# A change to a kernel

A Trainium2 kernel in raw Bass. Each change is traced through the code before it is run; then its result is given, and at the end why.

## The inputs

From the reference program:

~~~python
kernel_name = 'mk_prb_d2_jaxref_r8_1ea637'
~~~

The reference program's inputs, by name, type and shape:

~~~text
L0_attn_input_tensor: float32 [8, 512, 128]
L0_attn_in_proj_w: float32 [512, 128]
L0_attn_conv_w: float32 [256, 4]
L0_attn_conv_b: float32 [256]
L0_attn_x_proj_w: float32 [40, 256]
L0_attn_dt_proj_w: float32 [256, 8]
L0_attn_dt_proj_b: float32 [256]
L0_attn_A_log: float32 [256, 16]
L0_attn_D_skip: float32 [256]
L0_attn_out_proj_w: float32 [128, 256]
L0_attn_ln0_g: float32 [128]
L0_attn_ln0_b: float32 [128]
L0_attn_q_w: float32 [128, 128]
L0_attn_q_b: float32 [128]
L0_attn_k_w: float32 [128, 128]
L0_attn_k_b: float32 [128]
L0_attn_w_g: float32 [128, 1]
L0_attn_proj_w: float32 [128, 128]
L0_attn_proj_b: float32 [128]
L0_attn_fl_w: float32 [128, 128]
L0_attn_fl_b: float32 [128]
L0_attn_lni_g: float32 [128]
L0_attn_lni_b: float32 [128]
L0_attn_ln1_g: float32 [128]
L0_attn_ln1_b: float32 [128]
L0_attn_d1_w: float32 [512, 128]
L0_attn_d1_b: float32 [512]
L0_attn_d2_w: float32 [128, 512]
L0_attn_d2_b: float32 [128]
L0_attn_ln2_g: float32 [128]
L0_attn_ln2_b: float32 [128]
L0_ffn_W1: float32 [8, 128, 512]
L0_ffn_b1: float32 [8, 512]
L0_ffn_W2: float32 [8, 512, 128]
L0_ffn_b2: float32 [8, 128]
L0_ffn_Wr: float32 [128, 8]
L0_ffn_br: float32 [8]
L0_ffn_gamma: float32 [128]
L0_ffn_beta: float32 [128]
L1_attn_wq: float32 [1024, 128]
L1_attn_bq: float32 [1024]
L1_attn_wk: float32 [1024, 128]
L1_attn_bk: float32 [1024]
L1_attn_wv: float32 [1024, 128]
L1_attn_bv: float32 [1024]
L1_attn_wo: float32 [128, 1024]
L1_attn_bo: float32 [128]
L1_ffn_Wg: float32 [128, 8]
L1_ffn_bg: float32 [8]
L1_ffn_W1: float32 [8, 128, 512]
L1_ffn_W2: float32 [8, 512, 128]
L1_ffn_W3: float32 [8, 128, 512]
~~~

## The kernel

This version passes the check below. Parts that the changes do not touch are left out, as marked.

~~~python
from contextlib import ExitStack
import numpy as np
import concourse.bass as bass
from concourse import mybir
ALU = mybir.AluOpType
ACT = mybir.ActivationFunctionType
AX = mybir.AxisListType
F32 = mybir.dt.float32
BF16 = mybir.dt.bfloat16
U32 = mybir.dt.uint32
I32 = mybir.dt.int32
B, S, D = 8, 512, 128
P = 128
TILES = S // P
INNER = 2 * D
HALVES = INNER // P
STATES = 16
RANK = D // 16
TAPS = 4
PAD = TAPS - 1
HEADS, DK = 16, 64
PAIRS = HEADS // 2
EXPERTS = 8
HID = 4 * D
CHUNKS = HID // P
PICKS = 2
MOE_ROWS = P
MOE_TILES = (S * PICKS + EXPERTS * (MOE_ROWS - 1)) // MOE_ROWS
SLOTS = 3
# ... lines 30 to 42 left out
for _name, _n in (("in_res", INNER), ("x_bc", HALVES * 96), ("x_dt", HALVES * RANK),
                  ("out_proj", HALVES * D), ("q", D), ("k", D), ("proj", D), ("fl", D), ("d1", HID),
                  ("d2", CHUNKS * D), ("router", EXPERTS), ("gate", EXPERTS),
                  ("wq", HEADS * DK), ("wk", HEADS * DK),
                  ("wv", HEADS * DK), ("wo", PAIRS * D)):
    WEIGHTS[_name] = (sum(n for _, n in WEIGHTS.values()), _n)
N_WEIGHTS = sum(n for _, n in WEIGHTS.values())
class Signal:
    def __init__(self, ctx, nc, name, per, unit=1, lead=2):
        self.sem, self.per, self.unit, self.lead = ctx.enter_context(nc.semaphore(name)), per, unit, lead
    def at(self, b, k=None):
        k = self.per if k is None else k
        return b * (self.per * self.unit) + (self.lead * self.per + k) * self.unit
    def head_start(self, engine):
        engine.sem_inc(self.sem, self.lead * self.per * self.unit)
class Part:
    def __init__(self, signal, base, per):
        self.whole, self.sem, self.base, self.per = signal, signal.sem, base, per
    def at(self, b, k=None):
        return self.whole.at(b, self.base + (self.per if k is None else k))
# ... lines 63 to 68 stand in the diff
        self.centred, self.square, self.stats = centred, square, stats
        self.by_pe = Signal(ctx, nc, f"{name}_mean_var_spread", 3 if stats is not None else 1)
        self.s_mean, self.s_var, self.s_spread = (Part(self.by_pe, k, 1) for k in range(3))
        self.by_dve = Signal(ctx, nc, f"{name}_centred_root", 2 + ROOT_OPS if stats is not None else 1)
        self.s_centred, self.s_root = Part(self.by_dve, 0, 1), Part(self.by_dve, 1, 1 + ROOT_OPS)
        self.s_square = Signal(ctx, nc, f"{name}_square", 1)
def build(nc, xT, weights, vecs, conv_rows, dt_w, a_log, moe, experts,
          row_biases, cos, sin, identity, causal, row_of, in_u_w, outT):
    ctx = ExitStack()
    with ctx:
        def sb(name, shape, dt=F32):
            return ctx.enter_context(nc.sbuf_tensor(name, shape, dt))
        def signal(name, per=1, unit=1):
            return Signal(ctx, nc, name, per, unit)
        W = sb("W", [P, N_WEIGHTS])
        V_ = sb("V_", [P, N_VECS])
        def w(name, lo=0, n=P):
            at = WEIGHTS[name][0] + lo
            return W[:, at:at + n]
        def vec(name, k=0):
            at = VECS[name][0] + k
            return V_[:, at:at + 1]
# ... lines 91 to 93 left out
        MW = sb("MW", [P, SLOTS, MOE_COLS])
        XG = sb("XG", [P, MOE_TILES, D])
        XGT = sb("XGT", [P, MOE_TILES, MOE_ROWS])
# ... lines 97 to 115 left out
        avg = sb("avg", [P, P])
        ones = sb("ones", [P, P])
        wg_cols = sb("wg_cols", [P, P])
        X = sb("X", [P, S])
        XN = sb("XN", [P, PAD + S])
        xn = XN[:, PAD:PAD + S]
        US = sb("US", [P, HALVES, S])
        SR = sb("SR", [P, HALVES, S])
        DELTA = sb("DELTA", [P, HALVES, S])
        DU = sb("DU", [P, HALVES, S])
        DA = sb("DA", [P, 2, HALVES, S])
        D1 = sb("D1", [P, HALVES, S])
        HS = sb("HS", [P, HALVES, S])
        HC = sb("HC", [P, 2, HALVES, S])
        Y = sb("Y", [P, HALVES, S])
# ... lines 131 to 136 left out
        XNB = sb("XNB", [P, S])
        X2 = sb("X2", [P, S])
        XN2 = sb("XN2", [P, S])
        EW = sb("EW", [P, PICKS, EXPERT_COLS])
        REG = sb("REG", [P, 20, S])
        def reg(k):
            return REG[:, k, :]
        CX, CSQ, CR, H, QP, KP, Q, KN, LNI = (reg(k) for k in range(9))
# ... lines 145 to 151 stand in the diff
        PR = REG[:, 14:16, :]
        PT = REG[:, 16:18, :]
        O, OT = reg(18), reg(19)
        gate_s = sb("gate_s", [P, TILES, 64])
        YS, OUT = YG[:, 0, :, :], X3
        picked_rows = (XW, XTOK)
        HH = HC[:, :, :, :].rearrange("p a h s -> p (a h) s")
        ROT3 = sb("ROT3", [P, S])
        small = sb("small", [P, 64])
        stats = sb("stats", [P, 8, 3, 3 * TILES])
# ... lines 162 to 165 left out
        x_rows = nc.dram_tensor("x_rows", (MOE_TILES * MOE_ROWS, D), F32).ap()
        y_rows = nc.dram_tensor("y_rows", (MOE_TILES * MOE_ROWS, D), F32).ap()
        FB, FC, FM = (ctx.enter_context(nc.psum_tensor(n, [P, S], F32)) for n in ("FB", "FC", "FM"))
        G = [ctx.enter_context(nc.psum_tensor(f"G{k}", [P, S], F32)) for k in range(5)]
        n_loads, n_late = 16 * 10, 16 * 3
# ... lines 171 to 176 stand in the diff
        x_in = signal("x_in", 1, 16)
        xb_in = signal("xb_in", 1, 16)
        ew_in = [signal(f"ew_in{k}", 1, 16) for k in range(PICKS)]
        out_st = signal("out_st", 1, 16)
# ... lines 181 to 184 left out
        r_silu = signal("r_silu", 2)
        dt_mm, bc_mm = signal("dt_mm"), signal("bc_mm")
        dt_copy = signal("dt_copy")
        bc_split = signal("bc_split", 6)
        dp_mm = signal("dp_mm", 2)
        soft = signal("soft", 4)
        relu_d = signal("relu_d", 2)
# ... lines 192 to 203 left out
        m0_d = signal("m0_d")
# ... lines 205 to 209 left out
        qk_root = signal("qk_root", 2 + ROOT_OPS)
# ... lines 211 to 214 left out
        gu_d = signal("gu_d", 2 + ROOT_OPS + 1)
        g_act = signal("g_act")
        gk_d = signal("gk_d")
        proj_mm = signal("proj_mm")
        lni_d = signal("lni_d", 2)
# ... lines 220 to 226 stand in the diff
        l0a_d = signal("l0a_d", 3)
        xm_d = signal("xm_d", 2)
        lg_mm = signal("lg_mm")
        rt_d = signal("rt_d", 10)
# ... lines 231 to 234 left out
        e1_mm, e1_gelu = signal("e1_mm", PICKS * CHUNKS), signal("e1_gelu", PICKS * CHUNKS)
# ... lines 236 to 256 left out
        wo_mm = signal("wo_mm", PAIRS)
# ... lines 258 to 261 left out
        xtok_mm, xtok_c = signal("xtok_mm"), signal("xtok_c")
        pick_d = signal("pick_d", 3)
        rank_mm = signal("rank_mm")
        place_d = signal("place_d", 12)
        xw_d = signal("xw_d", PICKS)
        sc_in = Signal(ctx, nc, "sc_in", PICKS * TILES, 16, lead=0)
# ... lines 268 to 270 left out
        TURNS = -(-MOE_TILES // TILES)
        xt_mm, xt_copy = signal("xt_mm", TURNS), signal("xt_copy", TURNS)
        ug_mm = signal("ug_mm", MOE_TILES)
# ... lines 274 to 276 left out
        dn_mm = signal("dn_mm", MOE_TILES)
        yo_copy = signal("yo_copy", MOE_TILES)
        yo_st = [signal(f"yo_st{k}", MOE_TILES // SLOTS, 16) for k in range(SLOTS)]
        yg_in = Signal(ctx, nc, "yg_in", PICKS * TILES, 16, lead=0)
        ys_d = signal("ys_d")
# ... lines 282 to 291 stand in the diff
        g_stats = stats[:, 7, :, 0:1]
# ... lines 293 to 299 stand in the diff
                  gk_d, lni_d, hsm_d, m1_d, h2_d, m2_d, l0a_d, xm_d, rt_d, wb_d, yf_d, l0f_d, x2_d, xn2_d, rot_d,
                  nm_d, rec_d, o_d, x3_d, gt_d, pick_d, place_d, sx_d, hh_d, out_d] + [n.by_dve for n in norms]
        by_pool = [du_d, skip_y, y_add, y_gate, xnb_d, rope_d, xw_d, ys_d]
        by_sp = [x_in, xb_in, *ew_in, out_st, idx_rd, swap_in, tile_rd, *mw_in, xg_in, *yo_st]
# ... lines 304 to 311 left out
            PHASE_1 += [("t", u) for u in range(t_share(p), t_share(p + 1))]
            if p in X_AFTER:
                PHASE_1.append(("x", X_AFTER[p]))
# ... lines 315 to 321 stand in the diff
                ("mean_i", "b", FM, (ni.s_centred, 1)), ("ss", "b", FM, (qk_root, 2)),
# ... lines 323 to 333 stand in the diff
                ("up3", "b", FB, (e1_gelu, 4)), ("down0", "b", FM, (yf_d, 4)), ("up4", "b", FC, (e1_gelu, 5)),
                ("up5", "b", FB, (e1_gelu, 6)), ("up6", "b", FC, (e1_gelu, 7)), ("up7", "b", FB, (e1_gelu, 8)),
                ("down1", "b", FM, (yf_d, 5)), ("mean_f", "b", FB, (nf.s_centred, 1)), ("var_f", "b", FC, (nf.s_root, 1)),
                ("spread_f", "b", FB, (l0f_d, 1)), ("mean_n", "b", FC, (nx.s_centred, 1)),
                ("var_n", "b", FB, (nx.s_root, 1)), ("spread_n", "b", FC, (xn2_d, 1))):
            F_USES[key] = (of, bank, read)
        F_BANK = {key: bank for key, (of, bank, read) in F_USES.items()}
        n1.key, n0.key, ni.key, n_1.key, n_2.key, nf.key, nx.key = "x0i12fn"
# ... lines 342 to 350 left out
        RING = [G[0], G[1], FM]
        V_BANK = [G[2], G[3], G[0], FM]
# ... lines 353 to 496 left out
            sp.wait_ge(out_st.sem, out_st.at(B - 1))
        @block.tensor
        def _(pe):
# ... lines 500 to 506 stand in the diff
                    s = b if b is not None else f - 1
                    if F_BANK[key] is FM:
                        pe.wait_ge(p_exp.sem, p_exp.at(s - 1))
                    else:
                        pe.wait_ge(hc_mul.sem, hc_mul.at(s))
                else:
                    of, (read, k) = before
                    pe.wait_ge(read.sem, read.at(b if of == "b" else f, k))
                return F_BANK[key]
            def mean(n, of, b, f):
                out = bank("mean_" + n.key, b, f)
                pe.wait_ge(n.ready.sem, n.ready.at(of))
                pe.matmul(out[:, :], avg[:, :], n.x, start=True, stop=True).then_inc(n.s_mean.sem, 1)
            def token_sums(out, col, x, weights):
                for t in range(TILES):
                    mm = pe.matmul(out[:, col + t:col + t + 1], x[:, t * P:(t + 1) * P], weights[:, 0:1], start=True, stop=True)
                return mm
            def spread(out, columns, t0=0):
                for t in range(TILES):
                    mm = pe.matmul(out[:, t * P:(t + 1) * P], columns[:, t0 + t:t0 + t + 1].to_broadcast([P, P]), ident[:, :],
                                   start=True, stop=True)
                return mm
            def var(n, of, b, f):
                out = bank("var_" + n.key, b, f)
                pe.wait_ge(n.s_square.sem, n.s_square.at(of))
                token_sums(out, 0, n.square, avg).then_inc(n.s_var.sem, 1)
            def spread_root(n, of, b, f):
                out = bank("spread_" + n.key, b, f)
                pe.wait_ge(n.s_root.sem, n.s_root.at(of))
                spread(out, n.stats[:, 1, :]).then_inc(n.s_spread.sem, 1)
            def front_start(f, p, b):
# ... lines 538 to 543 left out
                elif p in (3, 4):
# ... lines 545 to 547 left out
                    for tap in range(TAPS):
                        mm = pe.matmul(out[:, :], conv_w[:, tap, h * P:(h + 1) * P], XN[:, tap:tap + S],
                                       start=tap == 0, stop=tap == TAPS - 1)
                    mm.then_inc(u_mm.sem, 1)
# ... lines 552 to 555 left out
                elif p == 7:
                    out = bank("bc", b, f)
                    pe.wait_ge(u_silu.sem, u_silu.at(f))
                    for h in range(HALVES):
                        mm = pe.matmul(out[0:96, :], w("x_bc", h * 96, 96), US[:, h, :], start=h == 0, stop=h == 1)
                    mm.then_inc(bc_mm.sem, 1)
                elif p == 8:
                    out = bank("dt", b, f)
                    for h in range(HALVES):
                        mm = pe.matmul(out[0:RANK, :], w("x_dt", h * RANK, RANK), US[:, h, :], start=h == 0, stop=h == 1)
                    mm.then_inc(dt_mm.sem, 1)
                elif p in (9, 10):
                    out = bank(f"dp{p - 9}", b, f)
                    pe.wait_ge(dt_copy.sem, dt_copy.at(f))
                    pe.matmul(out[:, :], dt_lhs[:, (p - 9) * P:(p - 8) * P], DT, start=True, stop=True).then_inc(dp_mm.sem, 1)
            def front_b(b, n, filtered=None):
                if n:
                    pe.wait_ge(db_mul.sem, db_mul.at(b, n))
                else:
                    pe.wait_ge(bc_split.sem, bc_split.at(b))
                    if filtered is not None:
                        pe.wait_ge(nx.s_root.sem, nx.s_root.at(filtered, 1))
                pe.matmul(FB[:, :], pick[:, n, :], S3[:, :], start=True, stop=True).then_inc(b_mm.sem, 1)
            def front_c(b, n, filtered=None):
# ... lines 580 to 583 left out
                pe.matmul(FC[:, :], pick[:, STATES + n, :], S3[:, :], start=True, stop=True).then_inc(c_mm.sem, 1)
            def filter_step(b, p, f):
                if p == -1:
                    out = bank("mamba", b, f)
                    pe.wait_ge(y_gate.sem, y_gate.at(b))
# ... lines 589 to 596 stand in the diff
                    pe.matmul(out[0:1, 16:16 + EXPERTS], small[:, 0:1], w("router", 0, EXPERTS), start=True, stop=True).then_inc(lg_mm.sem, 1)
                    var(n0, b, b, f)
                elif p == 2:
                    spread_root(n0, b, b, f)
                elif p == 3:
                    q_bank, k_bank = bank("q", b, f), bank("k", b, f)
                    pe.wait_ge(h_d.sem, h_d.at(b))
                    pe.matmul(q_bank[:, :], w("q"), H, start=True, stop=True).then_inc(q_mm.sem, 1)
                    pe.matmul(k_bank[:, :], w("k"), H, start=True, stop=True).then_inc(k_mm.sem, 1)
                    mean(ni, b, b, f)
                elif p == 4:
                    out = bank("ss", b, f)
# ... lines 609 to 611 left out
                    token_sums(out, TILES, M1, ones)
                    pe.wait_ge(ni.s_square.sem, ni.s_square.at(b))
                    token_sums(out, 2 * TILES, CSQ, avg).then_inc(qk_ss_mm.sem, 1)
                elif p == 5:
                    pe.wait_ge(qk_root.sem, qk_root.at(b))
                    for k, (key, done) in enumerate((("spread_q", qs_mm), ("spread_k", ks_mm), ("spread_i", is_mm))):
                        out = bank(key, b, f)
                        spread(out, qk_stats[:, 1, :], k * TILES).then_inc(done.sem, 1)
                elif p == 6:
                    out = bank("wb", b, f)
                    pe.wait_ge(rt_d.sem, rt_d.at(b, 10))
                    pe.matmul(out[:, 0:2], ones[0:1, :], small[0:1, 40:42], start=True, stop=True).then_inc(wb_mm.sem, 1)
                    out = bank("qw", b, f)
                    pe.wait_ge(q_gelu.sem, q_gelu.at(b))
                    pe.matmul(out[:, :], wg_cols[:, :], Q, start=True, stop=True).then_inc(qw_mm.sem, 1)
                elif p == 7:
                    out = bank("proj", b, f)
                    pe.wait_ge(gk_d.sem, gk_d.at(b))
                    pe.matmul(out[:, :], w("proj"), GK, start=True, stop=True).then_inc(proj_mm.sem, 1)
                elif p == 8:
# ... lines 632 to 639 stand in the diff
                    spread_root({11: n_1, 17: n_2, 25: nf, 28: nx}[p], b, b, f)
# ... lines 641 to 648 stand in the diff
                            pe.wait_ge(d1_gelu.sem, d1_gelu.at(b, c + 1))
                            pe.matmul(out[:, :], w("d2", c * D), F1[:, c, :], start=c == 0, stop=False)
                elif p == 14:
                    for c in range(2, CHUNKS):
                        pe.wait_ge(d1_gelu.sem, d1_gelu.at(b, c + 1))
                        mm = pe.matmul(F_BANK["d2"][:, :], w("d2", c * D), F1[:, c, :], start=False, stop=c == CHUNKS - 1)
                    mm.then_inc(d2_mm.sem, 1)
# ... lines 656 to 668 left out
            def expert_up(b, k, c0, f):
                pe.wait_ge(ew_in[k].sem, ew_in[k].at(b))
                for c in (c0, c0 + 1):
                    out = bank(f"up{k * CHUNKS + c}", b, f)
                    pe.matmul(out[:, :], EW[:, k, c * P:(c + 1) * P], XNB[:, :], start=True, stop=True).then_inc(e1_mm.sem, 1)
            def expert_down(b, k, c0, f):
                out = bank(f"down{k}", b, f) if c0 == 0 else F_BANK[f"down{k}"]
                for c in (c0, c0 + 1):
                    pe.wait_ge(e1_gelu.sem, e1_gelu.at(b, k * CHUNKS + c + 1))
                    mm = pe.matmul(out[:, :], EW[:, k, HID + c * D:HID + (c + 1) * D], F1[:, c, :],
                                   start=c == 0, stop=c == CHUNKS - 1)
                mm.then_inc(e2_mm.sem, 1)
            def turn_rows(b, g, bank):
                pe.wait_ge(xg_in.sem, xg_in.at(b))
                tiles = range(g * TILES, min((g + 1) * TILES, MOE_TILES))
                for k, i in enumerate(tiles):
                    mm = pe.transpose(bank[:, k * P:(k + 1) * P], XG[:, i, :], ident[:, :])
                mm.then_inc(xt_mm.sem, 1)
# ... lines 687 to 690 left out
            def up_gate(b, i):
# ... lines 692 to 696 left out
                for half in range(2):
                    for c in range(CHUNKS):
                        at = half * HID + c * P
                        mm = pe.matmul(G[g + half][:, c * P:(c + 1) * P], MW[:, i % SLOTS, at:at + P], XGT[:, i, :], start=True, stop=True)
                mm.then_inc(ug_mm.sem, 1)
            def down(b, i):
# ... lines 703 to 707 left out
                for c in range(CHUNKS):
                    mm = pe.matmul(G[4][:, 0:D], HH[:, i % 4, c * P:(c + 1) * P], MW[:, i % SLOTS, 2 * HID + c * D:2 * HID + (c + 1) * D],
                                   start=c == 0, stop=c == CHUNKS - 1, skip_group_check=True)
                mm.then_inc(dn_mm.sem, 1)
            def give_back(b, bank):
                pe.wait_ge(ys_d.sem, ys_d.at(b))
                for t in range(TILES):
                    mm = pe.transpose(bank[:, t * P:(t + 1) * P], YS[:, t, :], ident[:, :])
                mm.then_inc(yt_mm.sem, 1)
            def rank(b):
# ... lines 718 to 725 left out
                for t in range(TILES):
                    mm = pe.matmul(G[4][:, rows_at + width:rows_at + width + EXPERTS], ones_bf[:, :], picked[:, t * EXPERTS:(t + 1) * EXPERTS],
                                   start=t == 0, stop=t == TILES - 1, skip_group_check=True)
                mm.then_inc(rank_mm.sem, 1)
            def gate(b):
                pe.wait_ge(yo_copy.sem, yo_copy.at(b - 1))
                pe.wait_ge(xn2_d.sem, xn2_d.at(b))
                for t in range(TILES):
                    mm = pe.matmul(G[4][:, t * 8:(t + 1) * 8], XN2[:, t * P:(t + 1) * P], w("gate", 0, EXPERTS), start=True, stop=True)
# ... lines 735 to 743 left out
            def rows_out(b):
                n = 2 * TILES
                pe.wait_ge(v_copy.sem, v_copy.at(b, n + 1 - len(V_BANK)))
                for t in range(TILES):
                    mm = pe.transpose(V_BANK[n % len(V_BANK)][:, t * P:(t + 1) * P], XN2[:, t * P:(t + 1) * P], ident[:, :])
# ... lines 749 to 756 left out
            def project(b, m):
                j, name = m // 2, ("wq", "wk")[m % 2]
                bank = take(b, ("proj", m))
                pe.matmul(bank[:, :], w(name, j * P), XN2[:, :], start=True, stop=True).then_inc(pj_mm.sem, 1)
            def score(b, n):
# ... lines 762 to 764 left out
                bank = take(b, ("score", n))
# ... lines 766 to 770 left out
            def turn(b, n):
# ... lines 772 to 775 left out
                for c in range(t + 1):
                    mm = pe.transpose(G[2][:, c * P:(c + 1) * P], PR[:, n % 2, c * P:(c + 1) * P], ident[:, :])
                mm.then_inc(pt_mm.sem, 1)
            def weigh_values(b, n):
# ... lines 780 to 785 left out
                for c in range(t + 1):
                    mm = pe.matmul(G[3][:, col:col + DK], PT[:, n % 2, c * P:(c + 1) * P],
                                   V[:, c, j * P + h * DK:j * P + (h + 1) * DK], start=c == 0, stop=c == t)
                mm.then_inc(pv_mm.sem, 1)
            def turn_out(b, j):
                pe.wait_ge(o_d.sem, o_d.at(b, j + 1))
                bank = take(b, ("out", j))
                for t in range(TILES):
                    mm = pe.transpose(bank[:, t * P:(t + 1) * P], O[:, t * P:(t + 1) * P], ident[:, :])
# ... lines 795 to 851 left out
            def front(b):
                for p in range(12):
                    front_start(b, p, None)
                for n in range(STATES):
                    front_b(b, n)
# ... lines 857 to 863 stand in the diff
        @block.scalar
        def _(act):
            for s in by_act:
# ... lines 867 to 873 stand in the diff
            def front_start(f, p, b):
                if p == 0:
                    act.wait_ge(dp_mm.sem, dp_mm.at(f - 1))
                    square(n1, f)
                elif p in (3, 4):
# ... lines 879 to 882 left out
                    act.activation(US[:, h, :], F_BANK[f"u{h}"][:, :], ACT.Silu, bias=vec("conv_b", h)).then_inc(u_silu.sem, 1)
                elif p in (5, 6):
                    h = p - 5
                    act.wait_ge(r_mm.sem, r_mm.at(f, h + 1))
                    act.activation(SR[:, h, :], F_BANK[f"r{h}"][:, :], ACT.Silu).then_inc(r_silu.sem, 1)
                elif p in (9, 10):
# ... lines 889 to 892 left out
                    act.activation(D1[:, h, :], F_BANK[f"dp{h}"][:, :], ACT.Abs, bias=vec("dt_b", h)).then_inc(soft.sem, 1)
                    if h == 1:
                        act.wait_ge(soft.sem, soft.at(f, 2))
                        act.activation(D1[:, :, :], D1[:, :, :], ACT.Exp, scale=-1.0).then_inc(soft.sem, 1)
# ... lines 897 to 899 left out
            def front_step(b, n, halves=(0, 1)):
# ... lines 901 to 904 left out
                for h in halves:
                    act.activation(DA[:, n % 2, h, 1:S], DELTA[:, h, 1:S], ACT.Exp,
                                   scale=a_neg[:, h, n:n + 1]).then_inc(da_exp.sem, 1)
            def filter_step(b, p, f):
                if p == 0:
                    act.wait_ge(wo_mm.sem, wo_mm.at(b - 1))
                    square(n0, b)
                elif p == 3:
                    act.wait_ge(q_mm.sem, q_mm.at(b))
                    act.activation(TMP, F_BANK["q"][:, :], ACT.Square, bias=vec("q_b")).then_inc(qsq_d.sem, 1)
                    act.wait_ge(k_mm.sem, k_mm.at(b))
                    act.activation(M1, F_BANK["k"][:, :], ACT.Square, bias=vec("k_b")).then_inc(ksq_d.sem, 1)
# ... lines 917 to 928 left out
                    act.activation(YF, F_BANK["qw"][:, :], ACT.Square, accum_out=small[:, 43:44]).then_inc(g_act.sem, 1)
# ... lines 930 to 997 left out
            def copy_out(b, j):
                act.wait_ge(ot_mm.sem, ot_mm.at(b, j + 1))
                if j:
                    act.wait_ge(wo_mm.sem, wo_mm.at(b, j))
                act.activation(OT, ring_bank[("out", j)][:, :], ACT.Identity, bias=vec("bv", j)).then_inc(ot_copy.sem, 1)
# ... lines 1003 to 1038 left out
                    front_step(b, n)
            laps(act, front, phase_1, phase_2)
        @block.vector
        def _(dve):
            for s in by_dve:
                s.head_start(dve)
            dve.wait_ge(s_const, n_loads)
            dve.memset(avg[:, :], 1.0 / P).then_inc(s_made, 1)
            dve.memset(ones[:, :], 1.0).then_inc(s_made, 1)
            dve.memset(XN[:, 0:PAD], 0.0).then_inc(s_made, 1)
            dve.memset(DA[:, :, :, 0:1], 0.0).then_inc(s_made, 1)
            dve.tensor_copy(ident_bf[:, :], ident[:, :]).then_inc(s_made, 1)
            dve.tensor_copy(causal_bf[:, :], causal_f).then_inc(s_made, 1)
            dve.memset(ones_bf[:, :], 1.0).then_inc(s_made, 1)
            dve.tensor_scalar(lower_bf[:, :], causal_f, 0.0, None, ALU.is_lt).then_inc(s_made, 1)
            dve.memset(REG[:, 0:4, :], 0.0).then_inc(s_rows, 1)
            dve.tensor_copy(pick[:, :, :], row_of_sb[:, :].unsqueeze(2).to_broadcast([96, 2 * STATES, P])).then_inc(s_made, 1)
# ... lines 1056 to 1061 stand in the diff
                x, y, xyy = stats[:, 0, :], stats[:, 1, :], stats[:, 2, :]
                dve.wait_ge(done.sem, done.at(b, k))
                dve.tensor_scalar(y.bitcast(I32), x.bitcast(I32), -0.5, ROOT_GUESS, ALU.mult, ALU.add).then_inc(done.sem, 1)
                for step in range(ROOT_STEPS):
# ... lines 1066 to 1072 left out
            def centre(n, b):
                dve.wait_ge(n.s_mean.sem, n.s_mean.at(b))
                dve.tensor_tensor(n.centred, n.x, F_BANK["mean_" + n.key][:, :], ALU.subtract).then_inc(n.s_centred.sem, 1)
            def root(n, b):
                dve.wait_ge(n.s_var.sem, n.s_var.at(b))
                dve.tensor_scalar(n.stats[:, 0, :], F_BANK["var_" + n.key][:, 0:TILES], n.eps, None, ALU.add).then_inc(n.s_root.sem, 1)
                inverse_root(b, n.stats, n.s_root, 1)
            def affine(n, b, out, gain, bias, done):
                dve.wait_ge(n.s_spread.sem, n.s_spread.at(b))
                dve.scalar_tensor_tensor(out, n.centred, gain, F_BANK["spread_" + n.key][:, :], ALU.mult, ALU.mult).then_inc(done.sem, 1)
                dve.wait_ge(done.sem, done.at(b, 1))
                dve.tensor_scalar(out, out, bias, None, ALU.add).then_inc(done.sem, 1)
            def front_start(f, p, b):
# ... lines 1086 to 1091 left out
                elif p == 2:
                    dve.wait_ge(n1.s_spread.sem, n1.s_spread.at(f))
                    dve.tensor_tensor(xn, xn, F_BANK["spread_x"][:, :], ALU.mult).then_inc(xn_done.sem, 1)
                elif p == 7:
# ... lines 1096 to 1098 left out
                    dve.tensor_copy(S3[:, :], out[0:96, :]).then_inc(bc_split.sem, 1)
                    dve.wait_ge(bc_split.sem, bc_split.at(f, 1))
                    dve.tensor_tensor(R1, out[0:96, :], S3[:, :], ALU.subtract).then_inc(bc_split.sem, 1)
                    dve.wait_ge(bc_split.sem, bc_split.at(f, 2))
                    dve.tensor_copy(S3B[:, :], R1).then_inc(bc_split.sem, 1)
                    dve.wait_ge(bc_split.sem, bc_split.at(f, 3))
                    dve.tensor_tensor(R1[64:96, :], R1[64:96, :], S3B[64:96, :], ALU.subtract).then_inc(bc_split.sem, 1)
                    dve.tensor_copy(S3[32:64, :], S3B[32:64, :]).then_inc(bc_split.sem, 1)
                    dve.wait_ge(bc_split.sem, bc_split.at(f, 5))
                    dve.tensor_copy(S3[64:96, :], R1[64:96, :]).then_inc(bc_split.sem, 1)
                elif p == 8:
                    dve.wait_ge(bc_split.sem, bc_split.at(f))
                    dve.wait_ge(dt_mm.sem, dt_mm.at(f))
                    dve.tensor_copy(DT, F_BANK["dt"][0:RANK, :]).then_inc(dt_copy.sem, 1)
# ... lines 1113 to 1119 left out
            def softplus_relu(b, h):
                dve.wait_ge(soft.sem, soft.at(b, h + 1))
                dve.tensor_scalar(HS[:, h, :], F_BANK[f"dp{h}"][:, :], vec("dt_b", h), 0.0, ALU.add, ALU.max).then_inc(relu_d.sem, 1)
            def softplus(b):
# ... lines 1124 to 1128 left out
                dve.scalar_tensor_tensor(D1[:, :, :], DELTA[:, :, :], -1.0, D1[:, :, :], ALU.add, ALU.subtract).then_inc(wide_d.sem, 1)
            def softplus_sum(b):
                dve.wait_ge(wide_d.sem, wide_d.at(b, 2))
                dve.wait_ge(relu_d.sem, relu_d.at(b))
                dve.tensor_tensor(HS[:, :, :], HS[:, :, :], D1[:, :, :], ALU.subtract).then_inc(wide_d.sem, 1)
# ... lines 1134 to 1137 left out
            def front_step(b, n, part):
                if part == 0:
# ... lines 1140 to 1142 left out
                    dve.tensor_tensor(D1[:, :, :], DU[:, :, :], FB[:, :].unsqueeze(1).to_broadcast([P, HALVES, S]), ALU.mult).then_inc(db_mul.sem, 1)
# ... lines 1144 to 1148 left out
                else:
# ... lines 1150 to 1152 left out
                        dve.wait_ge(y_add.sem, y_add.at(b, n - 1))
                    elif n == 0:
                        dve.wait_ge(y_add.sem, y_add.at(b - 1))
                        dve.wait_ge(dn_mm.sem, dn_mm.at(b - 2))
# ... lines 1157 to 1169 stand in the diff
                elif p == 1:
                    root(n0, b)
                    dve.wait_ge(lg_mm.sem, lg_mm.at(b))
                    dve.tensor_tensor(small[0:1, 8:16], F_BANK["var_0"][0:1, 16:24], row_bias[0:1, 0:8], ALU.add).then_inc(rt_d.sem, 1)
                    dve.wait_ge(rt_d.sem, rt_d.at(b, 1))
                    dve.tensor_reduce(small[0:1, 4:5], small[0:1, 8:16], AX.X, ALU.max).then_inc(rt_d.sem, 1)
                    dve.wait_ge(rt_d.sem, rt_d.at(b, 2))
                    dve.tensor_scalar(small[0:1, 5:6], small[0:1, 4:5], -1.0, None, ALU.mult).then_inc(rt_d.sem, 1)
                elif p == 2:
                    affine(n0, b, H, vec("ln0_g"), vec("ln0_b"), h_d)
                elif p == 3:
                    dve.wait_ge(qsq_d.sem, qsq_d.at(b))
                    dve.tensor_scalar(QP, F_BANK["q"][:, :], vec("q_b"), None, ALU.add).then_inc(qp_d.sem, 1)
                    dve.wait_ge(ksq_d.sem, ksq_d.at(b))
                    dve.tensor_scalar(KP, F_BANK["k"][:, :], vec("k_b"), None, ALU.add).then_inc(kp_d.sem, 1)
                    centre(ni, b)
                    dve.wait_ge(rt_act.sem, rt_act.at(b, 1))
                    dve.reciprocal(small[0:1, 3:4], small[0:1, 6:7]).then_inc(rt_d.sem, 1)
                    dve.wait_ge(rt_d.sem, rt_d.at(b, 4))
                    dve.tensor_scalar(small[0:1, 48:56], small[0:1, 16:24], small[0:1, 3:4], None, ALU.mult).then_inc(rt_d.sem, 1)
# ... lines 1190 to 1192 left out
                    dve.max(small[0:1, 24:32], small[0:1, 48:56]).then_inc(rt_d.sem, 1)
                    dve.wait_ge(rt_d.sem, rt_d.at(b, 6))
                    dve.sem_inc(dve_passed, 1)
                    dve.max_index(pick_i[0:1, :], small[0:1, 24:32], small[0:1, 48:56]).then_inc(rt_d.sem, 1)
                    dve.tensor_scalar(small[0:1, 7:8], small[0:1, 24:25], -1.0, None, ALU.mult).then_inc(rt_d.sem, 1)
                elif p == 4:
                    dve.wait_ge(qk_ss_mm.sem, qk_ss_mm.at(b))
                    out = F_BANK["ss"]
                    dve.tensor_scalar(qk_stats[:, 0, 0:2 * TILES], out[:, 0:2 * TILES], TINY, None, ALU.max).then_inc(qk_root.sem, 1)
                    dve.tensor_scalar(qk_stats[:, 0, 2 * TILES:], out[:, 2 * TILES:3 * TILES], ni.eps, None, ALU.add).then_inc(qk_root.sem, 1)
                    inverse_root(b, qk_stats, qk_root, 2)
                    dve.wait_ge(rt_act.sem, rt_act.at(b, 2))
                    dve.reciprocal(small[0:1, 37:38], small[0:1, 36:37]).then_inc(rt_d.sem, 1)
                    dve.wait_ge(rt_d.sem, rt_d.at(b, 9))
                    dve.tensor_scalar(small[0:1, 40:42], small[0:1, 38:40], small[0:1, 37:38], None, ALU.mult).then_inc(rt_d.sem, 1)
                elif p == 5:
                    dve.wait_ge(qp_d.sem, qp_d.at(b))
                    dve.wait_ge(qs_mm.sem, qs_mm.at(b))
                    dve.tensor_tensor(CR, QP, F_BANK["spread_q"][:, :], ALU.mult).then_inc(qn_d.sem, 1)
                    dve.wait_ge(kp_d.sem, kp_d.at(b))
                    dve.wait_ge(ks_mm.sem, ks_mm.at(b))
                    dve.tensor_tensor(KN, KP, F_BANK["spread_k"][:, :], ALU.mult).then_inc(kn_d.sem, 1)
                    dve.wait_ge(is_mm.sem, is_mm.at(b))
                    dve.scalar_tensor_tensor(LNI, CX, vec("lni_g"), F_BANK["spread_i"][:, :], ALU.mult, ALU.mult).then_inc(lni_d.sem, 1)
                    dve.wait_ge(lni_d.sem, lni_d.at(b, 1))
                    dve.tensor_scalar(LNI, LNI, vec("lni_b"), None, ALU.add).then_inc(lni_d.sem, 1)
                elif p == 6:
# ... lines 1220 to 1226 stand in the diff
                    inverse_root(b, g_stats, gu_d, 2)
                    dve.wait_ge(gu_d.sem, gu_d.at(b, 2 + ROOT_OPS))
                    dve.tensor_scalar(small[:, 47:48], small[:, 42:43], float(D) ** -0.5, g_stats[:, 1, :], ALU.mult, ALU.mult).then_inc(gu_d.sem, 1)
                    dve.wait_ge(gu_d.sem, gu_d.at(b))
                    dve.wait_ge(kn_d.sem, kn_d.at(b))
                    dve.tensor_scalar(GK, KN, small[:, 47:48], None, ALU.mult).then_inc(gk_d.sem, 1)
                elif p == 7:
                    dve.wait_ge(lni_d.sem, lni_d.at(b))
                    dve.wait_ge(proj_mm.sem, proj_mm.at(b))
# ... lines 1236 to 1251 stand in the diff
                    dve.wait_ge(xb_in.sem, xb_in.at(b))
                    dve.wait_ge(l0a_d.sem, l0a_d.at(b, 2))
                    dve.tensor_tensor(L0A, L0A, XB, ALU.add).then_inc(l0a_d.sem, 1)
                    w0, w1 = small[:, 32:33], small[:, 33:34]
# ... lines 1256 to 1259 left out
                    dve.tensor_scalar(small[:, 34:35], EW[:, 0, at:at + 1], w0, None, ALU.mult).then_inc(yf_d.sem, 1)
                    dve.wait_ge(yf_d.sem, yf_d.at(b, 1))
                    dve.scalar_tensor_tensor(small[:, 35:36], EW[:, 1, at:at + 1], w1, small[:, 34:35], ALU.mult, ALU.add).then_inc(yf_d.sem, 1)
                    dve.wait_ge(yf_d.sem, yf_d.at(b, 2))
                    dve.tensor_scalar(YF, XNB[:, :], small[:, 35:36], None, ALU.add).then_inc(yf_d.sem, 1)
                elif p in (20, 22):
# ... lines 1266 to 1268 left out
                    dve.scalar_tensor_tensor(YF, F_BANK["down0"][:, :], small[:, 32 + k:33 + k], YF, ALU.mult, ALU.add).then_inc(yf_d.sem, 1)
                elif p == 25:
                    affine(nf, b, YF, vec("gamma"), vec("beta"), l0f_d)
# ... lines 1272 to 1274 left out
                elif p == 28:
                    dve.wait_ge(nx.s_spread.sem, nx.s_spread.at(b))
                    dve.tensor_tensor(XN2[:, :], nx.centred, F_BANK["spread_n"][:, :], ALU.mult).then_inc(xn2_d.sem, 1)
            def token_use(b, i, following):
# ... lines 1279 to 1281 left out
                if i >= 4:
                    dve.wait_ge(dn_mm.sem, dn_mm.at(b, i - 3))
# ... lines 1284 to 1287 left out
            def give_back(b, bank):
                dve.wait_ge(yt_mm.sem, yt_mm.at(b))
                dve.wait_ge(x3_d.sem, x3_d.at(b))
                dve.tensor_tensor(OUT[:, :], X3[:, :], bank[:, :], ALU.add).then_inc(out_d.sem, 1)
            def gate_top(b):
# ... lines 1293 to 1295 left out
                dve.tensor_tensor(gs[:, :, 0:8], G[4][:, 0:32].rearrange("p (t e) -> p t e", e=8),
                                  row_bias[:, 8:16].unsqueeze(1).to_broadcast([P, TILES, 8]), ALU.add).then_inc(gt_d.sem, 1)
# ... lines 1298 to 1389 left out
            def attention_end(b, following):
                dve.wait_ge(out_st.sem, out_st.at(b - 1))
                dve.wait_ge(wo_mm.sem, wo_mm.at(b))
                dve.scalar_tensor_tensor(X3[:, :], G[4][:, :], vec("bo"), X2[:, :], ALU.add, ALU.add).then_inc(x3_d.sem, 1)
# ... lines 1394 to 1427 left out
                        front_step(b, n, part)
            def late():
                dve.wait_ge(s_late, n_late)
# ... lines 1431 to 1437 stand in the diff
        @block.gpsimd
        def _(pool):
            for s in by_pool:
                s.head_start(pool)
            pool.wait_ge(s_const, n_loads)
            pool.tensor_tensor(conv_w[:, TAPS - 1, :], conv_w[:, TAPS - 1, :], in_u, ALU.mult).then_inc(s_made, 1)
            def front_skip(b):
# ... lines 1445 to 1447 left out
                for h in range(HALVES):
                    pool.tensor_scalar(Y[:, h, :], US[:, h, :], vec("D_skip", h), None, ALU.mult).then_inc(skip_y.sem, 1)
# ... lines 1450 to 1453 left out
            def front_copy(b):
# ... lines 1455 to 1457 left out
                pool.tensor_copy(XNB[:, :], xn).then_inc(xnb_d.sem, 1)
# ... lines 1459 to 1465 left out
            def front_end(b):
                pool.wait_ge(y_add.sem, y_add.at(b))
                pool.wait_ge(r_silu.sem, r_silu.at(b))
# ... lines 1469 to 1546 left out
def lay_out(inputs):
# ... lines 1548 to 1553 left out
    bc = x_w[:, RANK:]
# ... lines 1555 to 1605 left out
~~~

## The check

Each version is built for the chip and then run in the instruction-level simulator with its race detector on. The run must end, and the outputs must be finite and agree with the reference within bounds. A version can fail by a data race, a semaphore race, a deadlock, NaN or inf, wrong values, a read of memory that it has not written, or a refusal by the build. The simulator fills memory that was never written with NaN and refuses most reads of bytes that still belong to an earlier tile.

## Change 1, to the kernel above

~~~diff
--- before.py
+++ after.py
@@ -63,6 +63,14 @@
 ROOT_STEPS = 3
 ROOT_OPS = 1 + 3 * ROOT_STEPS
 ROOT_GUESS = float(0x5f3759df)
+class CentredNorm:
+    def __init__(self, ctx, nc, name, x, ready, eps, square, stats):
+        self.centred, self.s_centred, self.eps, self.square, self.stats = x, ready, eps, square, stats
+        self.by_pe = Signal(ctx, nc, f"{name}_var_spread", 2)
+        self.s_var, self.s_spread = (Part(self.by_pe, k, 1) for k in range(2))
+        self.by_dve = Signal(ctx, nc, f"{name}_root", 1 + ROOT_OPS)
+        self.s_root = Part(self.by_dve, 0, 1 + ROOT_OPS)
+        self.s_square = Signal(ctx, nc, f"{name}_square", 1)
 class Norm:
     def __init__(self, ctx, nc, name, x, ready, eps, centred, square, stats):
         self.x, self.ready, self.eps = x, ready, eps
@@ -145,7 +153,6 @@
         GK, M1, H2 = reg(9), reg(10), reg(11)
         F1 = REG[:, 12:16, :]
         L0A, XB, YF, TMP = (reg(k) for k in range(16, 20))
-        M2, M0 = QP, LNI
         V = REG[:, 0:8, :].rearrange("p (t h) s -> p t (h s)", t=TILES)
         ROT, ROT2 = reg(8), reg(9)
         QK = REG[:, 10:14, :].rearrange("p (r a) s -> p r a s", r=2)
@@ -171,6 +178,7 @@
         dve_passed, pool_passed, sp_passed = (ctx.enter_context(nc.semaphore(f"{e}_passed")) for e in ("dve", "pool", "sp"))
         s_const = ctx.enter_context(nc.semaphore("const_loaded"))
         s_late = ctx.enter_context(nc.semaphore("late_const_loaded"))
+        MADE = 26
         s_rows = ctx.enter_context(nc.semaphore("rows_cleared"))
         s_made = ctx.enter_context(nc.semaphore("const_made"))
         s_alog = ctx.enter_context(nc.semaphore("alog_exp"))
@@ -220,7 +228,9 @@
         hsm_d = signal("hsm_d")
         fl_mm = signal("fl_mm")
         m1_d = signal("m1_d")
-        h2_d = signal("h2_d", 2)
+        h2_d = signal("h2_d", 3)
+        h2_mean = signal("h2_mean")
+        s_bias = ctx.enter_context(nc.semaphore("bias_means"))
         d1_mm, d1_gelu = signal("d1_mm", CHUNKS), signal("d1_gelu", CHUNKS)
         d2_mm = signal("d2_mm")
         m2_d = signal("m2_d")
@@ -282,10 +292,10 @@
         yt_mm = signal("yt_mm")
         out_d = signal("out_d")
         n1 = Norm(ctx, nc, "norm_x", X[:, :], x_in, 1e-5, xn, FT[:, :], stats[:, 0, :, 0:TILES])
-        n0 = Norm(ctx, nc, "norm_0", M0, m0_d, 1e-12, CX, CSQ, stats[:, 1, :, 0:TILES])
+        n0 = CentredNorm(ctx, nc, "norm_0", CX, m0_d, 1e-12, CSQ, stats[:, 1, :, 0:TILES])
         ni = Norm(ctx, nc, "norm_i", H, h_d, 1e-12, CX, CSQ, None)
-        n_1 = Norm(ctx, nc, "norm_1", M1, m1_d, 1e-12, CX, CSQ, stats[:, 2, :, 0:TILES])
-        n_2 = Norm(ctx, nc, "norm_2", M2, m2_d, 1e-12, CX, CSQ, stats[:, 3, :, 0:TILES])
+        n_1 = CentredNorm(ctx, nc, "norm_1", CX, m1_d, 1e-12, CSQ, stats[:, 2, :, 0:TILES])
+        n_2 = CentredNorm(ctx, nc, "norm_2", CX, m2_d, 1e-12, CSQ, stats[:, 3, :, 0:TILES])
         nf = Norm(ctx, nc, "norm_f", YF, yf_d, 1e-5, CX, CSQ, stats[:, 4, :, 0:TILES])
         nx = Norm(ctx, nc, "norm_x2", X2[:, :], x2_d, 1e-5, CX, CSQ, stats[:, 5, :, 0:TILES])
         qk_stats = stats[:, 6, :, :]
@@ -293,7 +303,7 @@
         norms = (n1, n0, ni, n_1, n_2, nf, nx)
         by_pe = [u_mm, r_mm, dt_mm, bc_mm, dp_mm, b_mm, c_mm, m_mm, q_mm, k_mm, qk_ss_mm, qs_mm, ks_mm, is_mm, qw_mm, proj_mm, fl_mm,
                  d1_mm, d2_mm, lg_mm, wb_mm, e1_mm, e2_mm, v_mm, pj_mm, sc_mm, pt_mm, pv_mm, ot_mm, wo_mm, gl_mm,
-                 xtok_mm, rank_mm, xt_mm, ug_mm, dn_mm, yt_mm] + [n.by_pe for n in norms]
+                 xtok_mm, rank_mm, xt_mm, ug_mm, dn_mm, yt_mm, h2_mean] + [n.by_pe for n in norms]
         by_act = [biased, u_silu, r_silu, soft, da_exp, qsq_d, ksq_d, q_gelu, g_act, d1_gelu, rt_act,
                   e1_gelu, v_copy, p_exp, pt_copy, ot_copy, gt_act, sl_act, xtok_c, xt_copy, yo_copy] + [n.s_square for n in norms]
         by_dve = [qk_root, kn_d, qp_d, kp_d, xn_done, dt_copy, bc_split, relu_d, delta_d, wide_d, db_mul, scan_d, hc_mul, m0_d, h_d, qn_d, gu_d,
@@ -315,7 +325,6 @@
         F_USES = {}
         for key, of, bank, read in (
                 ("mean_x", "f", FM, (n1.s_centred, 1)), ("mamba", "b", FC, (m0_d, 1)),
-                ("mean_0", "b", FB, (n0.s_centred, 1)),
                 ("var_x", "f", FM, (n1.s_root, 1)), ("var_0", "b", FC, (rt_d, 1)),
                 ("spread_x", "f", FM, (xn_done, 1)), ("spread_0", "b", FB, (h_d, 1)),
                 ("u0", "f", FM, (u_silu, 1)), ("q", "b", FC, (qp_d, 1)), ("k", "b", FB, (kp_d, 1)),
@@ -323,11 +332,11 @@
                 ("spread_q", "b", FC, (qn_d, 1)), ("spread_k", "b", FB, (kn_d, 1)), ("spread_i", "b", FM, (lni_d, 1)),
                 ("qw", "b", FC, (g_act, 1)), ("wb", "b", FB, (wb_d, 1)), ("u1", "f", FM, (u_silu, 2)),
                 ("proj", "b", FB, (hsm_d, 1)), ("r0", "f", FM, (r_silu, 1)), ("fl", "b", FC, (m1_d, 1)),
-                ("r1", "f", FM, (r_silu, 2)), ("mean_1", "b", FB, (n_1.s_centred, 1)),
-                ("var_1", "b", FC, (n_1.s_root, 1)), ("bc", "f", FM, (bc_split, 2)), ("spread_1", "b", FB, (h2_d, 1)),
+                ("r1", "f", FM, (r_silu, 2)),
+                ("var_1", "b", FC, (n_1.s_root, 1)), ("bc", "f", FM, (bc_split, 2)), ("spread_1", "b", FB, (h2_d, 1)), ("mean_h", "b", FM, (h2_d, 3)),
                 ("dt", "f", FM, (dt_copy, 1)), ("d1_0", "b", FB, (d1_gelu, 1)), ("d1_1", "b", FC, (d1_gelu, 2)),
                 ("d1_2", "b", FB, (d1_gelu, 3)), ("d1_3", "b", FC, (d1_gelu, 4)), ("d2", "b", FM, (m2_d, 1)),
-                ("mean_2", "b", FB, (n_2.s_centred, 1)), ("dp0", "f", FM, (relu_d, 1)), ("var_2", "b", FC, (n_2.s_root, 1)),
+                ("dp0", "f", FM, (relu_d, 1)), ("var_2", "b", FC, (n_2.s_root, 1)),
                 ("dp1", "f", FM, (relu_d, 2)),
                 ("spread_2", "b", FB, (l0a_d, 1)),
                 ("up0", "b", FC, (e1_gelu, 1)), ("up1", "b", FB, (e1_gelu, 2)), ("up2", "b", FC, (e1_gelu, 3)),
@@ -500,7 +509,11 @@
             for s in by_pe:
                 s.head_start(pe)
             pe.wait_ge(s_const, n_loads)
-            pe.wait_ge(s_made, 15)
+            pe.wait_ge(s_made, 1)
+            for k, name in enumerate(("fl_b", "d2_b")):
+                mm = pe.matmul(FB[:, k:k + 1], avg[:, :], vec(name), start=True, stop=True)
+            mm.then_inc(s_bias, 1)
+            pe.wait_ge(s_made, MADE)
             def bank(key, b, f):
                 before = read_before(key, ("b" if b is not None else "") + ("f" if f is not None else ""))
                 if before is None:
@@ -589,8 +602,6 @@
                     for h in range(HALVES):
                         mm = pe.matmul(out[:, :], w("out_proj", h * D), Y[:, h, :], start=h == 0, stop=h == 1)
                     mm.then_inc(m_mm.sem, 1)
-                elif p == 0:
-                    mean(n0, b, b, f)
                 elif p == 1:
                     out = bank("var_0", b, f)
                     pe.wait_ge(xm_d.sem, xm_d.at(b))
@@ -632,8 +643,8 @@
                     out = bank("fl", b, f)
                     pe.wait_ge(hsm_d.sem, hsm_d.at(b))
                     pe.matmul(out[:, :], w("fl"), TMP, start=True, stop=True).then_inc(fl_mm.sem, 1)
-                elif p in (9, 15, 23, 26):
-                    mean({9: n_1, 15: n_2, 23: nf, 26: nx}[p], b, b, f)
+                elif p in (23, 26):
+                    mean({23: nf, 26: nx}[p], b, b, f)
                 elif p in (10, 16, 24, 27):
                     var({10: n_1, 16: n_2, 24: nf, 27: nx}[p], b, b, f)
                 elif p in (11, 17, 25, 28):
@@ -641,8 +652,11 @@
                 elif p in (12, 13):
                     for c in (2 * (p - 12), 2 * (p - 12) + 1):
                         out = bank(f"d1_{c}", b, f)
-                        pe.wait_ge(h2_d.sem, h2_d.at(b))
+                        pe.wait_ge(h2_d.sem, h2_d.at(b, 2))
                         pe.matmul(out[:, :], w("d1", c * P), H2, start=True, stop=True).then_inc(d1_mm.sem, 1)
+                    if p == 12:
+                        out = bank("mean_h", b, f)
+                        pe.matmul(out[:, :], avg[:, :], H2, start=True, stop=True).then_inc(h2_mean.sem, 1)
                     if p == 13:
                         out = bank("d2", b, f)
                         for c in range(2):
@@ -857,7 +871,7 @@
                     front_c(b, n)
             def late():
                 pe.wait_ge(s_late, n_late)
-                pe.wait_ge(s_made, 17)
+                pe.wait_ge(s_made, MADE + 2)
             def finish(t):
                 give_back(t, G[0])
             laps(pe, front, phase_1, phase_2, late, finish)
@@ -867,7 +881,7 @@
                 s.head_start(act)
             act.wait_ge(s_const, n_loads)
             act.activation(a_neg[:, :, :], a_neg[:, :, :], ACT.Exp).then_inc(s_alog, 1)
-            act.wait_ge(s_made, 15)
+            act.wait_ge(s_made, MADE)
             def square(n, b):
                 act.wait_ge(n.s_centred.sem, n.s_centred.at(b))
                 act.activation(n.square, n.centred, ACT.Square).then_inc(n.s_square.sem, 1)
@@ -1056,6 +1070,16 @@
             dve.tensor_copy(wg_cols[:, :], vec("w_g").to_broadcast([P, P])).then_inc(s_made, 1)
             for tap in range(TAPS - 1):
                 dve.tensor_tensor(conv_w[:, tap, :], conv_w[:, tap, :], in_u, ALU.mult).then_inc(s_made, 1)
+            for n, (name, chunks) in enumerate((("out_proj", HALVES), ("fl", 1), ("d2", CHUNKS))):
+                cols, sums = w(name, 0, chunks * D).rearrange("p (c d) -> p c d", d=D), small[:, 8 * n:8 * n + chunks]
+                dve.tensor_reduce(sums, cols, AX.X, ALU.add).then_inc(s_made, 1)
+                dve.wait_ge(s_made, 15 + 3 * n)
+                dve.tensor_scalar(sums, sums, 1.0 / D, None, ALU.mult).then_inc(s_made, 1)
+                dve.wait_ge(s_made, 16 + 3 * n)
+                dve.tensor_tensor(cols, cols, sums.unsqueeze(2).to_broadcast([P, chunks, D]), ALU.subtract).then_inc(s_made, 1)
+            dve.wait_ge(s_bias, 1)
+            for k, name in enumerate(("fl_b", "d2_b")):
+                dve.tensor_tensor(vec(name), vec(name), FB[:, k:k + 1], ALU.subtract).then_inc(s_made, 1)
             dve.wait_ge(s_alog, 1)
             dve.tensor_scalar(a_neg[:, :, :], a_neg[:, :, :], -1.0, None, ALU.mult).then_inc(s_made, 1)
             def inverse_root(b, stats, done, k):
@@ -1157,13 +1181,11 @@
                     dve.tensor_tensor(HC[:, n % 2, :, :], HS[:, :, :], FC[:, :].unsqueeze(1).to_broadcast([P, HALVES, S]), ALU.mult).then_inc(hc_mul.sem, 1)
             def filter_step(b, p, f):
                 if p == -1:
+                    dve.wait_ge(wo_mm.sem, wo_mm.at(b - 1))
                     dve.wait_ge(xnb_d.sem, xnb_d.at(b))
                     dve.wait_ge(m_mm.sem, m_mm.at(b))
-                    dve.tensor_tensor(M0, XNB[:, :], F_BANK["mamba"][:, :], ALU.add).then_inc(m0_d.sem, 1)
+                    dve.tensor_tensor(CX, XNB[:, :], F_BANK["mamba"][:, :], ALU.add).then_inc(m0_d.sem, 1)
                 elif p == 0:
-                    dve.wait_ge(wo_mm.sem, wo_mm.at(b - 1))
-                    dve.wait_ge(m0_d.sem, m0_d.at(b))
-                    centre(n0, b)
                     dve.tensor_reduce(small[:, 1:2], XNB[:, :], AX.X, ALU.add).then_inc(xm_d.sem, 1)
                     dve.wait_ge(xm_d.sem, xm_d.at(b, 1))
                     dve.tensor_scalar(small[:, 0:1], small[:, 1:2], 1.0 / S, None, ALU.mult).then_inc(xm_d.sem, 1)
@@ -1220,7 +1242,7 @@
                     dve.wait_ge(wb_mm.sem, wb_mm.at(b))
                     dve.tensor_copy(small[:, 32:34], F_BANK["wb"][:, 0:2]).then_inc(wb_d.sem, 1)
                     dve.wait_ge(qw_mm.sem, qw_mm.at(b))
-                    dve.tensor_tensor_reduce(out=CX, in0=Q, in1=F_BANK["qw"][:, :], scale=1.0, scalar=0.0, op0=ALU.mult, op1=ALU.add,
+                    dve.tensor_tensor_reduce(out=M1, in0=Q, in1=F_BANK["qw"][:, :], scale=1.0, scalar=0.0, op0=ALU.mult, op1=ALU.add,
                                              accum_out=small[:, 42:43]).then_inc(gu_d.sem, 1)
                     dve.wait_ge(g_act.sem, g_act.at(b))
                     dve.tensor_scalar(g_stats[:, 0, :], small[:, 43:44], 1.0 / D, TINY, ALU.mult, ALU.max).then_inc(gu_d.sem, 1)
@@ -1236,16 +1258,20 @@
                     dve.scalar_tensor_tensor(TMP, F_BANK["proj"][:, :], vec("proj_b"), LNI, ALU.add, ALU.mult).then_inc(hsm_d.sem, 1)
                 elif p == 8:
                     dve.wait_ge(fl_mm.sem, fl_mm.at(b))
-                    dve.scalar_tensor_tensor(M1, F_BANK["fl"][:, :], vec("fl_b"), H, ALU.add, ALU.add).then_inc(m1_d.sem, 1)
-                elif p in (9, 15, 23, 26):
-                    centre({9: n_1, 15: n_2, 23: nf, 26: nx}[p], b)
+                    dve.scalar_tensor_tensor(CX, F_BANK["fl"][:, :], vec("fl_b"), CX, ALU.add, ALU.add).then_inc(m1_d.sem, 1)
+                elif p in (23, 26):
+                    centre({23: nf, 26: nx}[p], b)
+                elif p == 12:
+                    dve.wait_ge(h2_mean.sem, h2_mean.at(b))
+                    dve.tensor_tensor(M1, H2, F_BANK["mean_h"][:, :], ALU.subtract).then_inc(h2_d.sem, 1)
                 elif p in (10, 16, 24, 27):
                     root({10: n_1, 16: n_2, 24: nf, 27: nx}[p], b)
                 elif p == 11:
                     affine(n_1, b, H2, vec("ln1_g"), vec("ln1_b"), h2_d)
                 elif p == 14:
                     dve.wait_ge(d2_mm.sem, d2_mm.at(b))
-                    dve.scalar_tensor_tensor(M2, F_BANK["d2"][:, :], vec("d2_b"), H2, ALU.add, ALU.add).then_inc(m2_d.sem, 1)
+                    dve.wait_ge(h2_d.sem, h2_d.at(b))
+                    dve.scalar_tensor_tensor(CX, F_BANK["d2"][:, :], vec("d2_b"), M1, ALU.add, ALU.add).then_inc(m2_d.sem, 1)
                 elif p == 17:
                     affine(n_2, b, L0A, vec("ln2_g"), vec("ln2_b"), l0a_d)
                 elif p == 18:
@@ -1431,7 +1457,7 @@
                 q_w, q_b = w("wq", 0, HEADS * DK), V_[:, VECS["bq"][0]:VECS["bq"][0] + PAIRS]
                 dve.tensor_scalar(q_w, q_w, DK ** -0.5, None, ALU.mult).then_inc(s_made, 1)
                 dve.tensor_scalar(q_b, q_b, DK ** -0.5, None, ALU.mult).then_inc(s_made, 1)
-                dve.wait_ge(s_made, 17)
+                dve.wait_ge(s_made, MADE + 2)
             def finish(t):
                 give_back(t, G[0])
             laps(dve, front, phase_1, phase_2, late, finish)
~~~

### Trace

1. The diff, hunk by hunk.
 - Class `CentredNorm`: no mean matmul. `by_pe` has per 2, `by_dve` has per 1 + `ROOT_OPS`, and `s_centred` is the caller's ready signal.
 - `M2, M0 = QP, LNI` removed.
 - `MADE = 26`.
 - `h2_d` goes from 2 to 3; new `h2_mean`; new raw semaphore `s_bias`.
 - `n0`, `n_1`, `n_2` become `CentredNorm` on `CX` (`REG` row 0).
 - `h2_mean` joins `by_pe`.
 - `F_USES`: `mean_0`, `mean_1`, `mean_2` removed, `mean_h` on `FM` added.
 - PE preamble: wait `s_made` 1, two matmuls into `FB[:, 0:2]`, `s_bias`, then wait `MADE`.
 - PE steps 0, 9 and 15 lose their means; step 12 gains the `mean_h` matmul.
 - PE `late`, ACT preamble and DVE `late`: new `s_made` thresholds.
 - DVE preamble: nine operations on `W` and `small`, two on `V_`.
 - DVE filter steps -1, 0, 6, 8, 9, 12, 14, 15: `M0`, `M1`, `M2` replaced by `CX`, and `M1` reused.

2. The total of `s_made`. DVE increments for `avg`, `ones`, `XN`, `DA`, `ident_bf`, `causal_bf`, `ones_bf`, `lower_bf` (8), `pick` (9), `wg_cols` (10), three taps (13) and `a_neg` (14). Pool adds one for `conv_w[:, TAPS - 1, :]`, giving 15, the old threshold. The new loop adds 9 and the biases add 2, giving 26. `late` adds 2, giving 28 = `MADE + 2`. The totals match.

3. The DVE waits inside the loop. Can `dve.wait_ge(s_made, 15 + 3 * n)` pass early? At n=0, DVE has issued 13 + 1 increments and Pool can add 1, so the most possible is 15 and all of them are needed. The scaling gives 16, the subtraction 17. For n=1 the waits are 18 and 19, with 18 and 19 the most possible. For n=2 they are 21 and 22, again exact. `a_neg` comes later on the same queue and cannot stand in. Pool's increment waits only on `s_const`, so there is no hang. These waits are unambiguous.

4. The PE wait: `pe.wait_ge(s_made, 1)`, then `pe.matmul(FB[:, k:k + 1], avg[:, :], vec(name), ...)`. The writer of `avg` is `dve.memset(avg[:, :], 1.0 / P).then_inc(s_made, 1)`, the first DVE increment. Is that the only increment that can bring `s_made` to 1? Pool's preamble is printed whole: head starts, `pool.wait_ge(s_const, n_loads)`, then `pool.tensor_tensor(conv_w[:, TAPS - 1, :], ..., ALU.mult).then_inc(s_made, 1)`. It waits for nothing from DVE. DVE's memset likewise waits only on `s_const`. So 0 to 1 can be made by Pool or by DVE.

5. Does anything else order `avg` before that matmul? Before it PE has only its head starts and `pe.wait_ge(s_const, n_loads)`, which covers loads, not the memset. The Trainium skill describes engines as independent processors that synchronise only through semaphores. If Pool finishes first, PE reads `avg` while it is unwritten. The old threshold of 15 needed every increment, which is why mixing the two engines was harmless there; the threshold 1 needs only one of two. This suspicion does not close: it is a wait that two different increments can meet. On the likely timing DVE may well finish first, but nothing enforces it.

6. The rest of the bias exchange. `mm.then_inc(s_bias, 1)` is on the second matmul, and the skill has matmuls completing in program order, so both columns are there when DVE passes `s_bias` at 1. DVE reads `FB[:, k:k + 1]` as its only PSUM operand and writes `V_`, which is legal. PE next writes `FB` only after `s_made` reaches 26, which includes both bias subtractions. No bank conflict arises. PE's `s_made` 26 needs DVE, DVE needs `s_bias`, and PE gives `s_bias` before waiting for 26, so no cycle exists. `a_neg` waits on `s_alog`, which ACT gives before its own wait for `MADE`.

7. Weight preparation. `cols` is a view of `W` with `chunks` groups of 128 and `sums` is `small[:, 8n : 8n + chunks]`, at most column 19. The reduce is along the free axis in fp32. Each dependent operation waits on the preceding increment. All PE readers are behind `MADE`. Which loads are in `s_const` rather than `s_late` is left out, so the arrival of `fl` and `d2` cannot be checked from the printed lines.

8. The meaning of the centring. Weight columns run over output features, so subtracting their mean makes each product zero-mean over partitions. `xn` is a normalised, gainless activation, copied to `XNB`, so `XNB + mamba` is centred. At step 8, `CX` holds `H` minus its mean from `centre(ni, b)`; adding the centred `fl` product and centred `fl_b` gives a centred sum. At step 14, `M1 = H2 - mean_h` plays the same part. The values agree.

9. Is `CX` kept from step 3 to 8? Step 6's `tensor_tensor_reduce` used to write `CX` and now writes `M1`. `M1` held the squares of `k`, last read by `token_sums(out, TILES, M1, ones)`, before `qk_ss_mm`, which DVE awaited at step 4. The ACT square of `CX` for `ni` feeds that same `qk_ss_mm`. The in-place write at step 8 is therefore ordered.

10. `CX` at step -1. It aliases `V`, read by the previous batch's attention; the moved `dve.wait_ge(wo_mm.sem, wo_mm.at(b - 1))` stands before the write. The ordering of the first write to `REG` row 0 after the zeroing transfers gated by `s_rows` depends on left-out lines.

11. `h2_d` with 3. `affine` gives 1 and 2, PE reads `H2` after `h2_d.at(b, 2)`, step 12 gives 3 after `h2_mean`, and step 14 waits for the full 3 before reading `M1`. `h2_mean` has its head start through `by_pe`. `mean_h` names `(h2_d, 3)` as its reader, so `FM`'s next user waits for it. The bank order beyond that rests on `read_before`, which is left out.

12. Weighing. The counting, the centring and the buffer moves hold as printed. The one open fault is step 4: `pe.wait_ge(s_made, 1)` intends DVE's memset but Pool's independent increment meets it too. It is reached at the very start of PE's program, before any filter step. Its consequence could be named an unordered read of `avg`, but its form is a semaphore wait satisfiable by unordered increments of two engines, which exists on every schedule. The forecast is a semaphore race.

Verdict before the run: it fails with a semaphore race (chance of passing: 10 in 100).

### Result

The version failed with a semaphore race.

~~~text
SemaphoreRace: PE (I-1549) waits for semaphore $106 const_made >= 1, which can be met by DVE (I-8770) (incremented it to 1) and also by DVE (I-8770) (incremented it to 1), DVE (I-8771) (incremented it to 2), DVE (I-8772) (incremented it to 3), DVE (I-8773) (incremented it to 4), DVE (I-8774) (incremented it to 5), DVE (I-8775) (incremented it to 6), DVE (I-8776) (incremented it to 7), DVE (I-8777) (incremented it to 8), DVE (I-8779) (incremented it to 9), DVE (I-8780) (incremented it to 10), DVE (I-8781) (incremented it to 11), DVE (I-8782) (incremented it to 13): on hardware the wait may pass after either.
~~~

## Trying a fix

Step 4 found this fault: `const_made` is `s_made`, and I-1549 is the new `pe.wait_ge(s_made, 1)`. The listed DVE increments skip 12, which fits Pool's `conv_w` increment. A repair needs a count that includes every increment able to precede `s_bias`: 13 + 9 from DVE and 1 from Pool, 23, or `MADE - 3`.

~~~diff
--- before.py
+++ after.py
@@ -510,5 +510,5 @@
                 s.head_start(pe)
             pe.wait_ge(s_const, n_loads)
-            pe.wait_ge(s_made, 1)
+            pe.wait_ge(s_made, MADE - 3)
             for k, name in enumerate(("fl_b", "d2_b")):
                 mm = pe.matmul(FB[:, k:k + 1], avg[:, :], vec(name), start=True, stop=True)
~~~

At 23 the wait needs every earlier increment, the `avg` memset included. The two bias subtractions and `a_neg` follow DVE's wait on `s_bias`, which PE gives only after this wait, so they cannot stand in, and no cycle arises. The remaining risk is a second fault in the change that this one hid, most likely the earlier write of `CX` against the zeroing of `REG`, or the loads of the centred weights, which rest on left-out lines. Chance of passing: 84 in 100.

The patched version deadlocked.

~~~text
DeadlockException: Deadlock detected!
simulate(): machine quiescent with 21 timeline(s) still parked — deadlock:
  core 0 I-11889: parked on SemWait { wait: SyncWait { sync_type: semaphore, id: 125, ant_name: Some("delta_d"), wait_mode: sem_ge_imm, wait_value: Some(4), wait_reg: None }, receive_overhead_ns: 35 }
  core 0 I-11892: parked on DeviceAcquire { device: Engine { engine: Pool, component: WAIT_STAGE }, role: OTHER, parts: DeviceParts { mask: 65535, mode: 0 } }
  core 0 I-130: parked on SemWait { wait: SyncWait { sync_type: semaphore, id: 189, ant_name: Some("rot_d"), wait_mode: sem_ge_imm, wait_value: Some(33), wait_reg: None }, receive_overhead_ns: 0 }
  core 0 I-1778: parked on DeviceAcquire { device: Engine { engine: PE, component: WAIT_STAGE }, role: OTHER, parts: DeviceParts { mask: 65535, mode: 0 } }
[cut]
~~~

### A second try, on top of the first

The first fault is gone; a deadlock that it hid now shows. The cut message has `delta_d` waited for at 4. With the likely one increment a batch and head start 2, that is batch 1's delta, fed by `dt`. `bank` makes each use wait for the reader of the use before it on its bank in `F_USES`. The change lists `mean_h` before `dt`, both on `FM`, so `dt` waits for `(h2_d, 3)`. DVE gives that after `h2_mean`, from the matmul that PE issues at step 12, after `d1_0` and `d1_1`. The table lists `dt` before those two, so PE likely issues it first and waits for its own later matmul. A repair can list `mean_h` in issue order: after `d1_1`, before `d2`. Moving the matmul instead would disturb its wait for `H2`.

~~~diff
--- before.py
+++ after.py
@@ -334,6 +334,6 @@
                 ("proj", "b", FB, (hsm_d, 1)), ("r0", "f", FM, (r_silu, 1)), ("fl", "b", FC, (m1_d, 1)),
                 ("r1", "f", FM, (r_silu, 2)),
-                ("var_1", "b", FC, (n_1.s_root, 1)), ("bc", "f", FM, (bc_split, 2)), ("spread_1", "b", FB, (h2_d, 1)), ("mean_h", "b", FM, (h2_d, 3)),
-                ("dt", "f", FM, (dt_copy, 1)), ("d1_0", "b", FB, (d1_gelu, 1)), ("d1_1", "b", FC, (d1_gelu, 2)),
+                ("var_1", "b", FC, (n_1.s_root, 1)), ("bc", "f", FM, (bc_split, 2)), ("spread_1", "b", FB, (h2_d, 1)),
+                ("dt", "f", FM, (dt_copy, 1)), ("d1_0", "b", FB, (d1_gelu, 1)), ("d1_1", "b", FC, (d1_gelu, 2)), ("mean_h", "b", FM, (h2_d, 3)),
                 ("d1_2", "b", FB, (d1_gelu, 3)), ("d1_3", "b", FC, (d1_gelu, 4)), ("d2", "b", FM, (m2_d, 1)),
                 ("dp0", "f", FM, (relu_d, 1)), ("var_2", "b", FC, (n_2.s_root, 1)),
~~~

Now `dt` follows the reader of `bc`, `mean_h` waits for `dt_copy`, and `d2` waits for `(h2_d, 3)`, which DVE gives at step 12 before `d2` is needed. Each wait points at work issued earlier, so the circle opens. No count or buffer changes. The risk is the left-out order of front and filter steps on PE and DVE, and a later fault at the early write of `CX`, which the run had not fully exercised. Chance of passing: 83 in 100.

The patched version passed the check.

The pass confirms both patches together in the simulator; the patched version was not run on a chip. Listing `mean_h` after `d1_1` cures the circle and keeps every matmul, though the issue order behind it was a guess at left-out lines. `MADE - 3` cures the ambiguity but adds more order than `avg` needs: the bias matmuls now wait for the weight centring too. The first try was wrong that a repair needs all 23. At 15 the wait counts 13 DVE increments, the first `tensor_reduce` and Pool's one, and every later increment follows DVE's own wait for 15, so 15 is unambiguous too (not run). Neither hunk was tested alone in a passing run.

## Why change 1 failed

Two rules decide the case. The first lies behind the race message: where every increment adds 1, as here, an increment that a wait for a count did not count must be ordered after the wait or after the increments that it counted. The message names only DVE increments, and the later ones follow the memset in DVE's program. Pool's increment is ordered after neither the wait nor the memset; that it is the racing one is read from the code and from the missing 12. The old threshold of 15 needed all 15 increments, so it did not matter whether Pool's or DVE's came first.

The second comes from the printed `bank` and the second run: on each PSUM bank the order of `F_USES` has to be the order in which PE issues the uses, because `bank`, through `read_before`, whose lines are left out, turns the preceding entry into a wait for its reader. The part of the deadlock message shown names neither `dt` nor `mean_h`; the passing run, whose last patch moves only the `mean_h` entry, supports this reading. If that reader depends on a matmul which PE issues later, PE waits for itself. Before the change `bc` stood directly before `dt` on `FM`, and its reader needed no later work of PE.

A chip could be harmed by the first fault: if Pool finishes first, PE may read `avg` before the memset, since the skill says engines synchronise only through semaphores. Wrong bias means would follow (not run).

The trace in hindsight. The forecast of a semaphore race was right. Step 4 decided it, by asking who else can bring `s_made` to 1, and step 5 found no other order on `avg`. The counts of steps 2 and 3 hold.

Step 12 says the ambiguity "exists on every schedule": the possibility does, but the early read of `avg` happens only if Pool finishes first. Its "one open fault" was too few. A deadlock stood behind it in the place that step 11 left to `read_before`: step 11 checked who reads `mean_h`, but not whether its place in `F_USES` matched the place of its matmul in PE's program. The printed table and step 12 of PE already gave reason to ask.

Steps 7 and 10 also leaned on left-out lines. The patched version's pass supports, for the simulator, the weight loads and the order of `CX`.

To carry over. When a change adds a low threshold on a semaphore that several engines increment, list every engine that can supply the first increments; a count that needs all of them is safe, and, where every increment adds 1, a smaller count is safe only if each increment left out is ordered after the wait or after the increments that it counts. When it adds an entry to a table that orders the uses of a bank, place the entry where the engine issues that use.
